# A change to a kernel

A Trainium2 kernel in raw Bass. Each change is traced through the code before it is run; then its result is given, and at the end why.

## The inputs

The reference program's inputs, by name, type and shape:

~~~text
x: float32 [6250, 256]
src: int32 [200000]
dst: int32 [200000]
edge_weight: float32 [200000]
L0_gnn_weight: float32 [256, 256]
L0_gnn_bias: float32 [256]
L0_mix_Wq: float32 [256, 256]
L0_mix_bq: float32 [256]
L0_mix_Wk: float32 [256, 256]
L0_mix_bk: float32 [256]
L0_mix_Wv: float32 [256, 256]
L0_mix_bv: float32 [256]
L0_mix_Wo: float32 [256, 256]
L0_mix_bo: float32 [256]
L0_mix_W1: float32 [256, 1024]
L0_mix_b1: float32 [1024]
L0_mix_W2: float32 [1024, 256]
L0_mix_b2: float32 [256]
L0_mix_ln1_g: float32 [256]
L0_mix_ln1_b: float32 [256]
L0_mix_ln2_g: float32 [256]
L0_mix_ln2_b: float32 [256]
L0_ffn_gamma: float32 [256]
L0_ffn_beta: float32 [256]
L0_ffn_Wr: float32 [256, 8]
L0_ffn_br: float32 [8]
L0_ffn_W1: float32 [8, 256, 512]
L0_ffn_b1: float32 [8, 512]
L0_ffn_W2: float32 [8, 512, 256]
L0_ffn_b2: float32 [8, 256]
~~~

## The kernel

This version passes the check below. Parts that the changes do not touch are left out, as marked.

~~~python
import concourse.bass as bass
from concourse import mybir
from contextlib import ExitStack
F32 = mybir.dt.float32
BF16 = mybir.dt.bfloat16
F16 = mybir.dt.float16
F32R = mybir.dt.float32r
I32 = mybir.dt.int32
I16 = mybir.dt.int16
U32 = mybir.dt.uint32
ALU = mybir.AluOpType
ACT = mybir.ActivationFunctionType
AX = mybir.AxisListType.X
ds = bass.ds
P = 128
N = 6250
NE = 200000
D = 256
KC = D // P
# ... lines 20 to 23 left out
E = 8
H = 512
HC = H // P
EPS = 1e-5
NB = -(-N // P)
# ... lines 29 to 37 left out
BATCH = JT * CH
NQ = -(-(EDGE_COLS + 1) // BATCH)
ECP = NQ * BATCH
PAIRS = NQ // 2
assert NQ == 2 * PAIRS and PAIRS == FULL + 2
NOWHERE = 60 * P
KEPT = 10
RUN = 16
KP = 104
NF = 4
RECW = NF
MARK = 0x20002000
LOW_BITS = 0x1FFF9FFF
assert (JT * P + NB * (RUN - 1)) // RUN <= KP
DUP = JT
MROWS = NB + DUP
assert MROWS == 56
ROOM = STREAMS * (RUN - 1)
HALF = 8
UNITS = HALF // 2
NG = (NE + NB * (ROOM + P - 1)) // P
STEPS_G = -(-NG // HALF)
NG = STEPS_G * HALF
ROWS = 4
HOTS = 3
AHEAD_HOT = HOTS - 1
AHEAD_LOW = AHEAD_HOT + 1
WIN = 8
NWIN = -(-STEPS_G // WIN)
NPART = 4
WT = WIN * HALF
FIRST = 2 * HALF
NSLOT = NG * P
assert NG % NPART == 0 and NG // NPART <= 512
ZERO_DMAS = 14
assert NSLOT * RECW % (P * ZERO_DMAS) == 0
ZW0 = NSLOT * RECW // (P * ZERO_DMAS)
DUMP = 2048
ZEROS = 400
assert KP * RUN <= DUMP
KV_LAST = (NB - 1) * 5 // 6
# ... lines 79 to 84 stand in the diff
def kv_at(s):
    return [b for b in range(NB) if kv_step(b) == s]
def local(g, s):
    return s - (BEGIN + g * EVERY)
TOPK = 2
PT = 2 * P
CAP = NB * P + PT
NPAIR = (TOPK * NB * P + E * (PT - 1)) // PT
ZW = D + E + 4
TOK = D + E
RING = 5
AHEAD = RING - 1
STEP = 4
LEAD = 4
STEPS = FULL + 2 - LEAD
LAST = STEPS * STEP
ZB = 3
assert TOPK * GB * P == STEP * PT
assert TOPK * GB * P * (STEPS + LEAD - 2) - E * (PT - 1) > PT * (LAST - 1)
assert LAST < NPAIR <= P
def wait(eng, sem, value, passed=None):
    eng.wait_ge(sem, value)
def wait_apart(eng, sem, value, passed):
    eng.wait_ge(sem, value)
    eng.sem_inc(passed, 1)
class Chain:
    def __init__(self, eng, sem, passed=None):
        self.eng, self.sem, self.base, self.off, self.k, self.passed = eng, sem, 0, 0, 0, passed
    def __call__(self, ins, apart=False):
        self.k += 1
        ins.then_inc(self.sem, 1)
        (wait_apart if apart else wait)(self.eng, self.sem, self.off + (self.base + self.k), self.passed)
    def later(self, ins):
        self.k += 1
        ins.then_inc(self.sem, 1)
    def turn(self, i, per):
        self.base, self.off, self.k = self.base + self.k, i * per, 0
    def end_turn(self, per):
        assert self.k == per, (self.k, per)
    def after(self, turns, per):
        self.base, self.off, self.k = self.base + turns * per, 0, 0
# ... lines 126 to 148 left out
def program(nc, x, src, dst, edge_weight, gnn_w, gnn_b, Wq, bq, Wk, bk, Wv, bv, Wo, bo,
            W1, b1, W2, b2, ln1_g, ln1_b, ln2_g, ln2_b, gamma, beta, Wr, br, eW1, eb1, eW2, eb2, out):
    support = nc.dram_tensor("support", (NB * P, D), F32).ap()
# ... lines 152 to 156 left out
    with ctx:
        def sem(name):
            return ctx.enter_context(nc.semaphore(name))
        def alloc(stack, name, shape, dt=F32):
            return stack.enter_context(nc.sbuf_tensor(name, shape, dt))
# ... lines 162 to 165 left out
        b1_cols = alloc(ctx, "b1_cols", [P, E, HC])
        ps = [ctx.enter_context(nc.psum_tensor(f"ps{i}", [P, 512], F32)) for i in range(8)]
        early = ExitStack()
        wg_sb = alloc(early, "wg_sb", [P, KC, D])
# ... lines 170 to 199 left out
        before = alloc(sorting, "before", [P, JT, JT, CH], BF16)
# ... lines 201 to 212 left out
        piece = alloc(sorting, "piece", [P, JT, P, CH], BF16)
        spread = alloc(sorting, "spread", [P, JT, RUN, NF, CH], BF16)
        onehot = [alloc(sorting, f"onehot{k}", [P, JT, NB, CH], BF16) for k in range(2)]
        place = alloc(sorting, "place", [P, JT, RUN, CH], BF16)
        same = alloc(sorting, "same", [P, JT, JT, CH], BF16)
        rec = [alloc(sorting, f"rec{k}", [P, CH, RUN, RECW], BF16) for k in range(2)]
        st_pos = [alloc(sorting, f"st_pos{k}", [P, CH], I32) for k in range(2)]
        tot = alloc(sorting, "tot", [P, STREAMS, NB])
        gcount = alloc(sorting, "gcount", [P, NB])
        gint = alloc(sorting, "gint", [P, NB], I32)
        runs = alloc(sorting, "runs", [P, STREAMS, NB + 1])
        runs_i = alloc(sorting, "runs_i", [P, 3, STREAMS, NB + 1], I32)
        runs_h = alloc(sorting, "runs_h", [P, 2, STREAMS, NB + 1], F16)
        nrun = alloc(sorting, "nrun", [P, CH, NB + 1], F32)
        first = alloc(sorting, "first", [P, CH, NB + 1])
        shift = alloc(sorting, "shift", [P, CH, NB + 1])
        reach = alloc(sorting, "reach", [P, CH, NB + 1])
        top_shift = alloc(sorting, "top_shift", [P, CH])
        rank = alloc(sorting, "rank", [P, NB, CH], F16)
        pos_i = alloc(sorting, "pos_i", [P, BATCH], I32)
        low_i = alloc(sorting, "low_i", [P, BATCH], I32)
        low_b = alloc(sorting, "low_b", [P, BATCH], BF16)
        high_b = alloc(sorting, "high_b", [P, BATCH], BF16)
        xin = alloc(sorting, "xin", [P, GB, D])
        xn1 = alloc(sorting, "xn1", [P, GB, D])
        xnT1 = alloc(sorting, "xnT1", [P, KC, GB * P])
        shift1 = alloc(sorting, "shift1", [P, GB])
        sup_sb = alloc(sorting, "sup_sb", [P, GB, D])
        tally = alloc(sorting, "tally", [P, NQ * CH, NB], F16)
        flags = alloc(sorting, "flags", [P, KEPT, JT * NB * CH], BF16)
        blank = alloc(sorting, "blank", [P, ZW0 // RECW, RECW], BF16)
        sorting.close()
        dest_i = alloc(early, "dest_i", [P, NG], I32)
        raws = [alloc(early, f"raws{a}", [P, WT, RECW], BF16) for a in range(2)]
        t_bits = alloc(early, "t_bits", [P, 3, WT], I32)
        t_dst = [alloc(early, f"t_dst{a}", [P, WT], I32) for a in range(2)]
        t_low = [alloc(early, f"t_low{a}", [P, WT], BF16) for a in range(2)]
        t_w = [alloc(early, f"t_w{a}", [P, WT]) for a in range(2)]
        rows = [alloc(early, f"rows{h}", [P, HALF, D]) for h in range(ROWS)]
        hot = [alloc(early, f"hot{h}", [P, HALF, P]) for h in range(HOTS)]
# ... lines 253 to 259 stand in the diff
        xb2 = alloc(early, "xb2", [P, GB, D])
        xnT = alloc(early, "xnT", [P, KC, GB * P])
        qneg = alloc(early, "qneg", [P, KC, GB * P])
        qphi = alloc(early, "qphi", [P, KC, GB * P])
        attnT = xnT
        tmp = qneg[:, :, :].rearrange("p c n -> p (c n)").rearrange("p (t d) -> p t d", d=D)
        fin = alloc(early, "fin", [P, GB, D])
        h1 = alloc(early, "h1", [P, GB, D])
        hT = xnT
        uT = alloc(early, "uT", [P, FC, GB * P])
        iota_g = uT[:, 0:4, :].rearrange("p a n -> p (a n)")[:, 0:NG]
        gflags = uT[:, 4:8, :].rearrange("p a n -> p (a n)")[:, 0:NG]
        kraw, kneg, krelu, kphi = tmp[:, 0:2, :], tmp[:, 2:4, :], fin[:, 0:2, :], fin[:, 2:4, :]
        vaug = h1[:, :, :].rearrange("p t d -> p (t d)")[:, 0:2 * KC * (P + 4)].rearrange("p (a c e) -> p a c e", a=2, c=KC)
        R = alloc(early, "R", [P, NB + 1, D])
        early.close()
        late = ExitStack()
        work = alloc(late, "work", [P, 5, GB * D])
        lrow_b = alloc(late, "lrow_b", [P, 2, D])
        router_f = alloc(late, "router_f", [P, KC, E])
        br_b = alloc(late, "br_b", [P, E])
        tri_l = alloc(late, "tri_l", [P, P])
        tok_all = alloc(late, "tok_all", [P, NB], I32)
        part_col = alloc(late, "part_col", [P, 1])
        first_row = alloc(late, "first_row", [P, E])
        empty = alloc(late, "empty", [P, 2, ZW])
        zx = [alloc(late, f"zx{r}", [P, GB, ZW]) for r in range(ZB)]
        zT = alloc(late, "zT", [P, KC, GB * P])
        lstats = alloc(late, "lstats", [P, GB, 6])
        lmv = alloc(late, "lmv", [P, 2, GB, 2])
        lrs = alloc(late, "lrs", [P, 2, GB])
        logit = alloc(late, "logit", [P, GB, E])
        top = alloc(late, "top", [P, GB, 8])
        topi = alloc(late, "topi", [P, GB, 8], U32)
        topf = alloc(late, "topf", [P, GB, 2])
        gw = alloc(late, "gw", [P, GB, 4])
        chosen = alloc(late, "chosen", [P, TOPK, GB, E])
        either = alloc(late, "either", [P, GB, E])
        share = alloc(late, "share", [P, TOPK, GB, E])
        run = alloc(late, "run", [P, GB + 1, E])
        rowpos = alloc(late, "rowpos", [P, GB, E])
        pick = share
        posf = alloc(late, "posf", [P, TOPK, GB])
        pos_r = [alloc(late, f"pos_r{r}", [P, TOPK, GB], I32) for r in range(ZB)]
        tail_f = alloc(late, "tail_f", [P, E])
        tail_i = alloc(late, "tail_i", [P, E], I32)
        filled_i = alloc(late, "filled_i", [P, E], I32)
        taken = alloc(late, "taken", [P, E])
        ends = alloc(late, "ends", [P, E])
        start = alloc(late, "start", [P, E])
        leap = alloc(late, "leap", [P, E])
        past = alloc(late, "past", [P, NPAIR - LAST, E])
        hops = alloc(late, "hops", [P, NPAIR - LAST])
        count_e = alloc(late, "count_e", [P, NPAIR - LAST])
        step_row = alloc(late, "step_row", [P, NPAIR - LAST])
        expert_i = alloc(late, "expert_i", [P, NPAIR], I32)
        row_i = alloc(late, "row_i", [P, NPAIR], I32)
        b1_sel = [alloc(late, f"b1_sel{q}", [P, HC]) for q in range(2)]
        y_w = [alloc(late, f"y_w{q}", [P, 2, D]) for q in range(2)]
        zt = [alloc(late, f"zt{r}", [P, 2, ZW]) for r in range(RING)]
        zt_t = [alloc(late, f"zt_t{q}", [P, KC, PT]) for q in range(2)]
        h_t = [alloc(late, f"h_t{q}", [P, HC, PT]) for q in range(2)]
        w1_sel = [alloc(late, f"w1_sel{q}", [P, KC * H]) for q in range(2)]
        b2_b = alloc(late, "b2_b", [P, E, D])
        below = alloc(late, "below", [P, 435])
        w_all = alloc(late, "w_all", [P, E, 2, HC * D])
        y = [work[:, k, :].rearrange("p (t d) -> p t d", d=D) for k in range(3)]
        xb = [work[:, 3 + k, :].rearrange("p (t d) -> p t d", d=D) for k in range(2)]
        late.close()
        edges_in = sem("edges_in")
        x_in = sem("x_in")
        mixw_in = sem("mixw_in")
        slots_zero = sem("slots_zero")
        consts = sem("consts")
        pool_seq = sem("pool_seq")
# ... lines 335 to 341 stand in the diff
        dst_done = sem("dst_done")
        z_ready = sem("z_ready")
        oh_done = sem("oh_done")
        oh_read = sem("oh_read")
        tot_done = sem("tot_done")
        gspan_done = sem("gspan_done")
        gcol_done = sem("gcol_done")
        idx_done = sem("idx_done")
        t1v_done = sem("t1v_done")
        op_done = sem("op_done")
        sorted_ = sem("sorted")
        rec_done = sem("rec_done")
        var_done = sem("var_done")
        std_done = sem("std_done")
        xn_done = sem("xn_done")
        tr_done = sem("tr_done")
        trc_done = sem("trc_done")
        kv_done = sem("kv_done")
        kraw_done = sem("kraw_done")
        v_read = sem("v_read")
        parted = sem("parted")
        counted = sem("counted")
        tallied = sem("tallied")
        starts_done = sem("starts_done")
        runs_done = sem("runs_done")
        kexp_done = sem("kexp_done")
        kphi_done = sem("kphi_done")
        acc_done = sem("acc_done")
        sup_done = sem("sup_done")
        sup_read = sem("sup_read")
        sup_stored = sem("sup_stored")
        kvacc_done = sem("kvacc_done")
        kvbd_done = sem("kvbd_done")
        iota_done = sem("iota_done")
        flags_done = sem("flags_done")
# ... lines 377 to 382 stand in the diff
        hot_done = sem("hot_done")
        kxn_done = sem("kxn_done")
        ktr_done = sem("ktr_done")
        ktrc_done = sem("ktrc_done")
        scale_done = sem("scale_done")
        summed = sem("summed")
        carried = sem("carried")
        r_zero = sem("r_zero")
        xn2_done = sem("xn2_done")
        xnb_ready = sem("xnb_ready")
        xnb_stored = sem("xnb_stored")
        tr2_done = sem("tr2_done")
        trc2_done = sem("trc2_done")
        q_done = sem("q_done")
        qneg_done = sem("qneg_done")
        qexp_done = sem("qexp_done")
        qphi_done = sem("qphi_done")
        att_done = sem("att_done")
        attn_done = sem("attn_done")
        wo_done = sem("wo_done")
        var1_done = sem("var1_done")
        std1_done = sem("std1_done")
        h1_done = sem("h1_done")
        trh_done = sem("trh_done")
        trhc_done = sem("trhc_done")
        ff1_done = sem("ff1_done")
        relu_done = sem("relu_done")
        ff2_done = sem("ff2_done")
        fin_read = sem("fin_read")
        var2_done = sem("var2_done")
        std2_done = sem("std2_done")
        mix_done = sem("mix_done")
        resid_stored = sem("resid_stored")
        late_in = sem("late_in")
        v_done = sem("v_done")
        var_t = sem("var_t")
        std_t = sem("std_t")
        z_done = sem("z_done")
        zt_done = sem("zt_done")
        ztc_done = sem("ztc_done")
# ... lines 423 to 448 left out
        gathered = [[sem(f"gathered{h}{q}") for q in range(UNITS)] for h in range(ROWS)]
# ... lines 450 to 460 left out
        def flagged(q, k, kept):
            if kept:
                return flags[:, ds(q, 1), :].rearrange("p a (j b c) -> p (a j) b c", b=NB, c=CH)
            return onehot[k][:, :, :, :]
        def converted(s):
            return 1 if s * HALF < FIRST else s // WIN + 2
# ... lines 467 to 470 left out
        def sends_before(g, k):
            return sum(16 * TOPK * blocks(n) for n in range(k, g + 1, ZB))
# ... lines 473 to 476 left out
        def _(sp):
            split = P * EDGE_COLS
            sp.wait_ge(e_ready, 1)
            for buf, a in ((eb[:, :].bitcast(I32), src), (ea[:, :].bitcast(I32), dst), (ec[:, :], edge_weight)):
                sp.dma_start(buf[:, 0:EDGE_COLS], a[0:split].rearrange("(p j) -> p j", p=P)).then_inc(edges_in, 16)
                with nc.allow_non_contiguous_dma(reason="the edges left over, one a partition"):
                    sp.dma_start(buf[0:TAILE, EDGE_COLS:EDGE_COLS + 1], a[split:NE].rearrange("(p j) -> p j", j=1)).then_inc(edges_in, 16)
            def load_x(to, g, nb, done):
                if nb == GB:
                    sp.dma_start(to[:, :, :], x[ds(g * (GB * P), GB * P), :].rearrange("(t p) d -> p t d", p=P)).then_inc(done, 16)
# ... lines 487 to 489 left out
            for w, a in ((wg_sb[:, :, :], gnn_w), (wkv_sb[:, :, 0:D], Wk), (wkv_sb[:, :, D:2 * D], Wv),
# ... lines 491 to 494 left out
            sp.dma_start(bkv_b[:, 0:D], bk.partition_broadcast(P)).then_inc(mixw_in, 16)
            sp.dma_start(bkv_b[:, D:2 * D], bv.partition_broadcast(P)).then_inc(mixw_in, 16)
            with nc.allow_non_contiguous_dma(reason="bias columns, a few kilobytes"):
                sp.dma_start(bq_col[:, :], bq.rearrange("(c p) -> p c", p=P)).then_inc(mixw_in, 16)
                sp.dma_start(b1_col[:, :], b1.rearrange("(c p) -> p c", p=P)).then_inc(mixw_in, 16)
            with sp.Fori(1, FULL) as g:
                sp.wait_ge(xn_done, g)
                load_x(xin, g, GB, x_in)
            sp.wait_ge(xn_done, FULL)
            load_x(xin, FULL, 1, x_in)
            sp.wait_ge(op_done, KEPT)
            sp.wait_ge(oh_read, NQ + KEPT)
            sp.wait_ge(z_ready, 1)
            sp.dma_start(R[:, :, :].rearrange("p a d -> p (a d)").bitcast(BF16).rearrange("p (a w) -> p a w", w=ZEROS),
                         zeros[:, None, :].to_broadcast([P, (NB + 1) * D * 2 // ZEROS, ZEROS])).then_inc(r_zero, 16)
            for s in range(STREAMS):
                sp.wait_ge(scattered[s], SCAT_ALL)
            sp.wait_ge(sup_stored, STORES)
            table = slots[0:NSLOT, :].rearrange("(g p) c -> p g c", p=P)
            def load_slots(w):
                n = min(WT, NG - w * WT)
                if w >= 2:
                    sp.wait_ge(conv_done, w)
                lo = FIRST if w == 0 else 0
                sp.dma_start(raws[w % 2][:, lo:n, :], table[:, w * WT + lo:w * WT + n, :]).then_inc(raw_in[w % 2], 16)
            sp.dma_start(raws[0][:, 0:FIRST, :], table[:, 0:FIRST, :]).then_inc(first_in, 16)
            load_slots(0)
            load_x(xa, 0, GB, xa_in)
            load_slots(1)
            load_x(xf, 0, GB, xf_in)
            with nc.allow_non_contiguous_dma(reason="bias columns, a few kilobytes"):
                for e in range(E):
                    sp.dma_start(b1_cols[:, e, :], eb1[e, :].rearrange("(f p) -> p f", p=P)).then_inc(cols_in, 16)
            def load_rows(to, a, g, done):
                row = g * (GB * P)
                sp.dma_start(to[:, 0:blocks(g), :], a[row:row + blocks(g) * P, :].rearrange("(t p) d -> p t d", p=P)).then_inc(done, 16)
            def load_expert(e):
                for n, (w, chunks) in enumerate(((eW1, KC), (eW2, HC))):
                    sp.dma_start(w_all[:, e, n, :].rearrange("p (c n) -> p c n", c=chunks),
                                 w[e, :, :].rearrange("(c p) n -> p c n", p=P)).then_inc(weights_in, 16)
            def first_tail_loads():
# ... lines 536 to 541 stand in the diff
                    load_rows(y[g], resid, g, y_in[g])
                for k, a in enumerate((gamma, beta)):
                    sp.dma_start(lrow_b[:, k, :], a.partition_broadcast(P)).then_inc(late_in, 16)
                sp.dma_start(br_b[:, :], br.partition_broadcast(P)).then_inc(late_in, 16)
                sp.dma_start(router_f[:, :, :], Wr.rearrange("(c p) n -> p c n", p=P)).then_inc(late_in, 16)
                for e in EARLY:
                    load_expert(e)
            def store_resid(g):
                row = g * (GB * P)
# ... lines 551 to 557 stand in the diff
                        sp.wait_ge(kxn_done, g)
                        load_x(xa, g, blocks(g), xa_in)
                    if b % GB == 0 and g == FULL + 1:
                        sp.wait_ge(kxn_done, g)
                        load_x(xa, 0, GB, xa_in)
                if s % WIN == 2 and s // WIN + 2 < NWIN:
                    load_slots(s // WIN + 2)
                for g in range(FULL + 1):
                    if local(g, s) == -1:
                        row = g * (GB * P)
                        sp.wait_ge(xnb_ready, g + 1)
                        sp.dma_start(xnb[row:row + blocks(g) * P, :].rearrange("(t p) d -> p t d", p=P),
                                     xb2[:, 0:blocks(g), :]).then_inc(xnb_stored, 16)
                        if g < FULL:
                            load_x(xa, g + 1, blocks(g + 1), xa_in)
                    if local(g, s) == 18 and g < FULL:
                        store_resid(g)
                        load_x(xf, g + 1, blocks(g + 1), xf_in)
                if s == LOADED + 1:
                    first_tail_loads()
            store_resid(FULL)
            def store_v(g):
                row = g * (GB * P)
                sp.wait_ge(v_done, g + 1)
                if g < FULL:
                    sp.dma_start(out[row:row + GB * P, :].rearrange("(t p) d -> p t d", p=P),
                                 y[g % 3][:, :, :]).then_inc(v_stored[g % 3], 16)
                else:
                    sp.dma_start(out[row:N, :], y[g % 3][0:LASTN, 0, :]).then_inc(v_stored[g % 3], 16)
            def load_xb(g):
                if g <= FULL:
                    load_rows(xb[g % 2], xnb, g, xb_in[g % 2])
            def load_y(g):
                if g <= FULL:
                    sp.wait_ge(z_done, g - 2)
                    sp.wait_ge(v_stored[g % 3], stores_before(g - 3, g % 3))
                    load_rows(y[g % 3], resid, g, y_in[g % 3])
            store_v(0)
            load_xb(2)
            sp.wait_ge(resid_stored, STORES)
            sp.wait_ge(carried, NG)
# ... lines 599 to 605 left out
            def load_pair(i):
# ... lines 607 to 615 left out
                row = sp.value_load(row_i[0:1, i:i + 1], min_val=0, max_val=E * CAP)
                sp.dma_start(zt[i % RING][:, :, :], routed[ds(row, PT), :].rearrange("(t p) c -> p t c", p=P)).then_inc(zt_in[i % RING], 16)
# ... lines 618 to 633 left out
        def _(pool):
# ... lines 635 to 654 left out
            pool.affine_select(out=ident[:, :], in_=ones[:, :], compare_op=ALU.is_equal, fill=0.0, base=0,
                               pattern=[[-1, P]], channel_multiplier=1)
            pool.iota(iota_k[:, :, :], [[RUN, KP], [0, CH]], base=0, channel_multiplier=0, allow_small_or_imprecise_dtypes=True)
            pool.iota(iota_r[:, :, :], [[1, RUN], [0, CH]], base=0, channel_multiplier=0, allow_small_or_imprecise_dtypes=True)
            pool.memset(before[:, :, :, :], 0.0)
            seq(pool.memset(fresh[:, :, :], 1.0))
            for j in range(1, JT):
                pool.memset(before[:, j, 0:j, :], 1.0)
            pool.memset(fresh[:, :, 0:1], 0.0)
            pool.memset(nrun[:, :, 0:1], 0.0)
            for s in range(STREAMS):
                pool.memset(runs[:, s, NB:NB + 1], float(NSLOT + s * DUMP))
            bv3 = blockones[:, :].rearrange("p (h d) -> p h d", d=DH)
            seq(pool.affine_select(out=bv3, in_=ones[:, :].rearrange("p (h d) -> p h d", d=DH), compare_op=ALU.is_ge,
                                   fill=0.0, base=0, pattern=[[-DH, P // DH], [0, DH]], channel_multiplier=1))
            pool.affine_select(out=bv3, in_=bv3, compare_op=ALU.is_ge, fill=0.0, base=DH - 1,
                               pattern=[[DH, P // DH], [0, DH]], channel_multiplier=-1).then_inc(consts, 1)
            pool.wait_ge(slots_zero, 16 * ZERO_DMAS)
            def scatter(q, k):
                wait_apart(pool, idx_done, q + 1, pool_passed)
                for c in range(CH):
                    s = c % STREAMS
                    if c % (CH // 2) == 0:
                        wait_apart(pool, rec_done, q * 2 + (c // (CH // 2) + 1), pool_passed)
                    if c >= STREAMS or not (isinstance(q, int) and q == 0):
                        wait_apart(pool, scattered[s], q * (16 * CH // STREAMS) + 16 * (c // STREAMS), pool_passed)
                    pool.indirect_dma_start(
                        out=slots, out_offset=bass.IndirectOffsetOnAxis(ap=st_pos[k][0:KP, c:c + 1], axis=0),
                        in_=rec[k][0:KP, c, :, :].rearrange("p r f -> p (r f)"), in_offset=None).then_inc(scattered[s], 16)
            def pair(i, nb, nxt, kept):
                for k in range(2):
                    scatter(i * 2 + k, k)
            over_sort(pool, None, 0, pair)
            for s in range(STREAMS):
                pool.wait_ge(scattered[s], SCAT_ALL)
            pool.wait_ge(sup_stored, STORES)
            pool.memset(nought[:, :], 0.0)
            pool.iota(iota_x[:, :, :], [[1, P], [0, HALF]], base=0, channel_multiplier=0, allow_small_or_imprecise_dtypes=True)
            pool.iota(iota_g, [[1, NG]], base=0, channel_multiplier=0, allow_small_or_imprecise_dtypes=True).then_inc(iota_done, 1)
            for s in range(STEPS_G):
                a, h = s // WIN % 2, s % ROWS
# ... lines 696 to 701 stand in the diff
                    pool.indirect_dma_start(
                        out=rows[h][:, j, :], out_offset=None, in_=support,
                        in_offset=bass.IndirectOffsetOnAxis(ap=t_dst[a][:, col:col + 1], axis=0)).then_inc(gathered[h][j // 2], 16)
            pool.wait_ge(ff2_done, FULL + 1)
            seq(pool.memset(empty[:, :, :], 0.0))
            pool.affine_select(out=tri_l[:, :], in_=ones[:, :], compare_op=ALU.is_gt, fill=0.0, base=0,
                               pattern=[[1, P]], channel_multiplier=-1)
            for t in range(2):
                pool.iota(empty[:, t, TOK:TOK + 1].bitcast(I32), [[0, 1]], base=NB * P + t, channel_multiplier=2)
            pool.iota(tok_all[:, :], [[P, NB]], base=0, channel_multiplier=1)
            pool.iota(part_col[:, :], [[0, 1]], base=0, channel_multiplier=2, allow_small_or_imprecise_dtypes=True)
            seq(pool.iota(first_row[:, :], [[CAP, E]], base=0, channel_multiplier=0, allow_small_or_imprecise_dtypes=True))
            pool.sem_inc(const_l, 1)
            pool.dma_start(routed[E * CAP:E * CAP + PT, :].rearrange("(t p) c -> p t c", p=P), empty[:, :, :]).then_inc(empty_in, 16)
            def send(g, first, last):
                pool.wait_ge(place_done, g + 1)
                for n in range(first, min(last, TOPK * blocks(g))):
                    j, m = n // TOPK, n % TOPK
                    pool.indirect_dma_start(
                        out=routed, out_offset=bass.IndirectOffsetOnAxis(ap=pos_r[g % ZB][:, m, j:j + 1], axis=0),
                        in_=zx[g % ZB][:, j, :], in_offset=None).then_inc(z_sent[g % ZB], 16)
            def send_tails(first, last):
                pool.wait_ge(tail_done, 1)
                for e in range(first, last):
                    pool.indirect_dma_start(
                        out=routed, out_offset=bass.IndirectOffsetOnAxis(ap=tail_i[:, e:e + 1], axis=0),
                        in_=empty[:, :, :].rearrange("p t c -> p (t c)"), in_offset=None).then_inc(tail_sent, 16)
            def add_pair(i):
                if i % STEP == 0 and i <= LAST:
                    for k in range(3):
                        pool.wait_ge(v_stored[k], stores_before(needed(i // STEP), k))
                if i == 0:
                    pool.wait_ge(empty_in, 16)
                if i:
                    pool.wait_ge(y_added, 32 * i)
                pool.wait_ge(y_done, i + 1)
                for t in range(2):
                    pool.indirect_dma_start(
                        out=out, out_offset=bass.IndirectOffsetOnAxis(ap=zt[i % RING][:, t, TOK:TOK + 1].bitcast(I32), axis=0),
                        in_=y_w[i % 2][:, t, :], in_offset=None, bounds_check=N - 1, oob_is_err=False,
# ... lines 742 to 760 left out
        def _(pe):
# ... lines 762 to 767 left out
            def sum_tally(q):
                pe.wait_ge(tallied, q + 1)
                pe.matmul(counts, lhsT=ident_h[:, :], rhs=tally[:, ds(q * CH, CH), :].rearrange("p c b -> p (c b)"),
# ... lines 771 to 806 left out
            def next_runs(q):
                for c in range(0, CH, STREAMS):
                    last = pe.matmul(begins[:, :, 0:NB], lhsT=ident_h[:, :], rhs=tally[:, ds(q * CH - (CH - c), CH), :],
# ... lines 810 to 834 left out
            def products(i, j):
                if j == 0:
                    pe.wait_ge(trc_done, i + 1)
                if j >= 2 or not (isinstance(i, int) and i == 0):
                    pe.wait_ge(sup_read, i * GB + (j - 1))
                for c in range(KC):
                    last = pe.matmul(ps[5 + j % 2][:, 0:D], lhsT=xnT1[:, c, j * P:(j + 1) * P], rhs=wg_sb[:, c, :],
                                     start=(c == 0), stop=(c == KC - 1))
                last.then_inc(sup_done, 1)
            def turn(i, nb):
                pe.wait_ge(xn_done, i + 1)
                if not (isinstance(i, int) and i == 0):
                    pe.wait_ge(trc_done, i)
                transposes(nb, xn1, (4, 7), tr_done)
            def pair(i, nb, nxt, kept):
                ranks(i * 2 + 1, 1, kept >= 1)
                if nb > 1:
                    products(i, 1)
                    products(i, 2)
                    products(i, 3)
                sort(i * 2, 0)
                if nb or nxt:
                    ranks(i * 2 + 2, 0, kept == 2)
                if nxt:
                    turn(i + 1, nxt)
                sort(i * 2 + 1, 1, (0,))
                if nxt:
                    products(i + 1, 0)
                sort(i * 2 + 1, 1, (1,))
            pe.wait_ge(mixw_in, 16 * MIXW_DMAS)
            ranks(0, 0, True)
            turn(0, GB)
            products(0, 0)
            over_sort(pe, None, 0, pair)
            pe.wait_ge(flags_done, 1)
            for k in range(NPART):
                w = NG // NPART
                last = pe.matmul(ps[k][:, 0:w], lhsT=ones[0:NB, :], rhs=gflags[0:NB, k * w:(k + 1) * w], start=True, stop=True)
            last.then_inc(flags_summed, 1)
            pe.wait_ge(dest_done, 1)
            def sum_half(s):
# ... lines 876 to 886 stand in the diff
                pe.wait_ge(kxn_done, g + 1)
                if g:
                    pe.wait_ge(ktrc_done, g)
                transposes(blocks(g), xn, (4, 5), ktr_done)
            def key_value(b):
                g, j = b // GB, b % GB
                pe.wait_ge(ktrc_done, g + 1)
                if b:
                    pe.wait_ge(kraw_done, b)
                    pe.wait_ge(v_read, b)
                for c in range(KC):
                    last = pe.matmul(ps[6][:, :], lhsT=xnT[:, c, j * P:(j + 1) * P], rhs=wkv_sb[:, c, :],
                                     start=(c == 0), stop=(c == KC - 1))
                last.then_inc(kv_done, 1)
            def accumulate(b):
                n = P if b < NB - 1 else LASTN
                pe.wait_ge(kphi_done, b + 1)
                for c in range(KC):
                    last = pe.matmul(ps[7][:, c * (P + 4):c * (P + 4) + P + 1], lhsT=kphi[0:n, b % 2, c * P:(c + 1) * P],
                                     rhs=vaug[0:n, b % 2, c, 0:P + 1], start=False, stop=False, skip_group_check=True)
                last.then_inc(acc_done, 1)
            def query(n, nb):
                T = nb * P
                pe.wait_ge(trc2_done, n + 1)
                for hh in range(KC):
                    for c in range(KC):
                        last = pe.matmul(ps[4 + hh][:, 0:T], lhsT=wq_sb[:, c, hh * P:(hh + 1) * P], rhs=xnT[:, c, 0:T],
                                         start=(c == 0), stop=(c == KC - 1))
                last.then_inc(q_done, 1)
            def attention(n, nb, prev):
                T = nb * P
                pe.wait_ge(qphi_done, n + 1)
                if n == 0:
                    pe.wait_ge(kvbd_done, 1)
                if prev:
                    pe.wait_ge(fin_read, n)
                for hh in range(KC):
                    pe.matmul(ps[6 + hh][:, 0:T], lhsT=kvbd[:, hh, :], rhs=qphi[:, hh, 0:T], start=True, stop=True)
                    last = pe.matmul(ps[4 + hh][:, 0:T], lhsT=ksel[:, hh, :], rhs=qphi[:, hh, 0:T], start=True, stop=True)
                last.then_inc(att_done, 1)
# ... lines 927 to 954 left out
            for s in range(STEPS_G):
# ... lines 956 to 992 left out
            def turned(g, nb):
# ... lines 994 to 1005 left out
            def ranked(g, nb):
                pe.wait_ge(mask_done, g + 1)
                row = either[:, 0:nb, :].rearrange("p t e -> p (t e)")
                pe.matmul(ps[7][:, 0:nb * E], lhsT=tri_l[:, :], rhs=row, start=True, stop=True)
                pe.matmul(ps[7][:, GB * E:(GB + nb) * E], lhsT=ones[:, :], rhs=row, start=True, stop=True).then_inc(rank_done, 1)
            pe.wait_ge(late_in, 16 * LATE_DMAS)
            pe.wait_ge(const_l, 1)
            turned(0, GB)
            routes(0, GB)
            turned(1, GB)
# ... lines 1016 to 1018 left out
            turned(2, GB)
            routes(2, GB)
            ranked(2, GB)
            turned(3, GB)
# ... lines 1023 to 1031 left out
            def up(i):
# ... lines 1033 to 1035 left out
                e = pe.value_load(expert_i[0:1, i:i + 1], min_val=0, max_val=E - 1)
# ... lines 1037 to 1048 left out
            def down(i, e):
# ... lines 1050 to 1052 left out
                for t in range(2):
                    for f in range(HC):
                        last = pe.matmul(ps[3][:, t * D:(t + 1) * D], lhsT=h_t[q][:, f, t * P:(t + 1) * P],
                                         rhs=w_all[:, ds(e, 1), 1, f * D:(f + 1) * D].rearrange("p e n -> p (e n)"),
                                         start=(f == 0), stop=(f == HC - 1))
# ... lines 1058 to 1060 left out
            for i in range(NPAIR + 1):
# ... lines 1062 to 1070 left out
                if j == 1 and n <= FULL:
                    turned(n, blocks(n))
# ... lines 1073 to 1076 left out
        def _(act):
# ... lines 1078 to 1107 left out
            def count(q):
                if not (isinstance(q, int) and q == 0):
                    act.wait_ge(t1v_done, q)
                act.activation(nrun[:, :, 1:NB + 1], tally[:, ds(q * CH, CH), :], ACT.Copy,
# ... lines 1112 to 1114 left out
            def take(i, j, nb):
# ... lines 1116 to 1119 left out
                if j == nb - 1:
                    act.wait_ge(sup_read, i * GB + nb)
                    act.dma_start(support[ds(i * (GB * P), nb * P), :].rearrange("(t p) d -> p t d", p=P),
# ... lines 1123 to 1158 left out
            def weigh_edges(s):
                a, h, o = s // WIN % 2, s % 2, s % HOTS
                act.wait_ge(is_low_done, s + 1)
                act.wait_ge(conv_done, converted(s))
                if s >= HOTS:
                    act.wait_ge(summed, (s - HOTS + 1) * UNITS)
                for k in range(HALF):
                    col = s % WIN * HALF + k
                    last = act.activation(hot[o][:, k, :], is_low[h][:, :, k], ACT.Copy, scale=t_w[a][:, col:col + 1])
# ... lines 1168 to 1178 left out
            for s in range(STEPS_G):
                if s + AHEAD_HOT < STEPS_G:
# ... lines 1181 to 1206 left out
            def turned(g):
# ... lines 1208 to 1221 left out
            turned(0)
            deviation(1)
            odds(0)
            turned(1)
            odds(1)
            deviation(2)
            turned(2)
            deviation(3)
            odds(2)
            turned(3)
# ... lines 1232 to 1248 left out
            def take_up(i):
# ... lines 1250 to 1252 left out
                e = act.value_load(expert_i[0:1, i:i + 1], min_val=0, max_val=E - 1)
                if i >= 2:
                    act.wait_ge(up_done, (i - 1) * 2)
                act.activation(w1_sel[q][:, :], w_all[:, ds(e, 1), 0, :].rearrange("p e n -> p (e n)"), ACT.Copy).then_inc(w1_done, 1)
# ... lines 1257 to 1260 left out
            for i in range(NPAIR):
# ... lines 1262 to 1269 left out
                if j == 1 and n <= FULL:
                    turned(n)
# ... lines 1272 to 1276 left out
        def _(dve):
            seq = Chain(dve, dve_seq, dve_passed)
            srci, dsti, shifted = [e[:, :].bitcast(I32) for e in (eb, ea, ed)]
# ... lines 1280 to 1284 left out
            weight = ec[:, :].bitcast(I32)
# ... lines 1286 to 1300 left out
            def flag(q, k, n, kept=False):
                if not kept:
                    dve.wait_ge(oh_read, n - 1)
                dve.tensor_tensor(out=flagged(q, k, kept),
                                  in0=bkt[:, ds(q * BATCH, BATCH)].rearrange("p (j c) -> p j c", c=CH)[:, :, None, :].to_broadcast([P, JT, NB, CH]),
# ... lines 1306 to 1351 left out
            def position(q, k, kept):
                b3 = bkt[:, ds(q * BATCH, BATCH)].rearrange("p (j c) -> p j c", c=CH)
# ... lines 1354 to 1365 left out
                with nc.allow_low_precision(reason="whole numbers below 2048"):
# ... lines 1367 to 1371 left out
            def spread_out(q, k):
# ... lines 1373 to 1379 left out
                dve.tensor_tensor(out=spread[:, :, :, :, :].rearrange("p j r f c -> p (j r) f c"),
                                  in0=place[:, :, :, :].rearrange("p j r c -> p (j r) c")[:, :, None, :].to_broadcast([P, JT * RUN, NF, CH]),
                                  in1=fields[:, ds(q * JT, JT), :, :].rearrange("p j f c -> p j (f c)")[:, :, None, :].to_broadcast([P, JT, RUN, NF * CH]),
                                  op=ALU.mult).then_inc(op_done, 1)
            def moments(source, nb, m, done):
                for j in range(nb):
                    last = dve.bn_stats(out=stats[:, j, :], in_=source[:, j, :])
                seq(last, apart=True)
# ... lines 1388 to 1390 left out
            def normalise(i, nb):
                dve.wait_ge(std_done, i + 1)
                seq(dve.reciprocal(out=frs[:, 0:nb], in_=frs[:, 0:nb]))
                dve.tensor_copy(out=mv[:, ds(i * GB, nb), :], in_=fmv[:, 0:nb, :])
                dve.tensor_copy(out=rstd[:, ds(i * GB, nb)], in_=frs[:, 0:nb])
# ... lines 1396 to 1434 left out
            def wide(row, nb):
                return row_b[:, row:row + 1, :].to_broadcast([P, nb, D])
            def convert(w, lo=0, hi=WT):
                a, n = w % 2, min(hi, NG - w * WT)
                words = raws[a][:, :, :].rearrange("p t c -> p (t c)").bitcast(I32).rearrange("p (t c) -> p t c", c=2)
                w_word, word = words[:, lo:n, 0], words[:, lo:n, 1]
                bits = [t_bits[:, k, lo:n] for k in range(3)]
                weight = t_w[a][:, lo:n].bitcast(I32)
                if w == 0 and lo == 0:
# ... lines 1444 to 1446 left out
                if w >= 2:
                    dve.wait_ge(hot_done, (w - 1) * WIN)
                dve.tensor_scalar(out=t_dst[a][:, lo:n], in0=word, scalar1=16, scalar2=0x1FFF, op0=ALU.logical_shift_right,
                                  op1=ALU.bitwise_and).then_inc(dst_done, 1)
# ... lines 1451 to 1454 left out
                dve.tensor_copy(out=t_low[a][:, lo:n], in_=bits[0])
# ... lines 1456 to 1458 left out
            def select(s):
                a, h = s // WIN % 2, s % 2
                if s >= 2:
                    dve.wait_ge(hot_done, s - 1)
                col = s % WIN * HALF
                dve.tensor_tensor(out=is_low[h][:, :, :], in0=iota_x[:, :, :],
                                  in1=t_low[a][:, None, col:col + HALF].to_broadcast([P, P, HALF]), op=ALU.is_equal).then_inc(is_low_done, 1)
            def carry_on(s):
                _, where = nc.values_load_multi_w_load_instructions(
                    dest_i[0:1, s * HALF:(s + 1) * HALF], [mybir.EngineType.DVE], min_val=0, max_val=NB,
                    skip_runtime_bounds_check_because="a sum over NB rows of flags that are 0 or 1")
                for q in range(UNITS):
                    for t in range(2):
                        g = s * HALF + q * 2 + t
                        there = R[:, ds(where[q * 2 + t], 1), :].rearrange("p a d -> p (a d)")
                        if g:
                            dve.wait_ge(carried, g)
                        if t == 0:
                            dve.wait_ge(summed, s * UNITS + q + 1)
# ... lines 1478 to 1576 left out
            for s in range(STEPS_G):
                if s + AHEAD_LOW < STEPS_G:
                    select(s + AHEAD_LOW)
                carry_on(s)
                if s % WIN == 1 and s // WIN + 1 < NWIN:
                    convert(s // WIN + 1)
# ... lines 1583 to 1626 left out
            def spread_of(g):
# ... lines 1628 to 1631 left out
                seq(last, apart=True)
# ... lines 1633 to 1652 left out
            def prefer(n):
                nb = blocks(n)
                dve.wait_ge(logit_done, n + 1)
                seq(dve.tensor_tensor(out=logit[:, 0:nb, :], in0=ps[6][:, 0:nb * E].rearrange("p (t e) -> p t e", e=E),
                                      in1=br_b[:, None, :].to_broadcast([P, nb, E]), op=ALU.add), apart=True)
                for j in range(nb):
                    last = dve.max(out=top[:, j, :], in_=logit[:, j, :])
                seq(last, apart=True)
# ... lines 1661 to 1673 left out
            def weigh_shares(n):
# ... lines 1675 to 1684 left out
                dve.tensor_copy(out=z[:, 0:nb, TOK].bitcast(I32), in_=tok_all[:, n * GB:n * GB + nb])
# ... lines 1686 to 1759 left out
            def choose(i):
# ... lines 1761 to 1763 left out
                e = dve.value_load(expert_i[0:1, i:i + 1], min_val=0, max_val=E - 1)
                if i >= 2:
                    dve.wait_ge(gelu_done, i * 2 - 2)
                dve.tensor_copy(out=b1_sel[q][:, :], in_=b1_cols[:, ds(e, 1), :].rearrange("p e f -> p (e f)")).then_inc(picked, 1)
                return e
            def weigh(i, e):
# ... lines 1770 to 1773 left out
                seq(dve.tensor_tensor(out=y_w[q][:, :, :], in0=ps[3][:, :].rearrange("p (t d) -> p t d", d=D),
                                      in1=b2_b[:, ds(e, 1), :].to_broadcast([P, 2, D]), op=ALU.add))
                for t in range(2):
                    last = dve.tensor_scalar(out=y_w[q][:, t, :], in0=y_w[q][:, t, :], scalar1=zt[i % RING][:, t, D:D + E][:, ds(e, 1)],
# ... lines 1778 to 1827 left out
~~~

## The check

Each version is built for the chip and then run in the instruction-level simulator with its race detector on. The run must end, and the outputs must be finite and agree with the reference within bounds. A version can fail by a data race, a semaphore race, a deadlock, NaN or inf, wrong values, a read of memory that it has not written, or a refusal by the build. The simulator fills memory that was never written with NaN and refuses most reads of bytes that still belong to an earlier tile.

## Change 1, to the kernel above

~~~diff
--- before.py
+++ after.py
@@ -79,6 +79,10 @@
 BEGIN = KV_LAST + 2
 EVERY = 12
 LOADED = BEGIN + FULL * EVERY + 12
+SP_STEPS = [s for s in range(2 * WIN - 1, LOADED, WIN)]
+ROWS_STEP = P // WIN
+def by_sp(s, j):
+    return s in SP_STEPS and j == HALF - 1
 assert BEGIN + FULL * EVERY + 16 < STEPS_G
 def kv_step(b):
     return b * 5 // 6
@@ -253,7 +257,8 @@
         is_low = [alloc(early, f"is_low{h}", [P, P, HALF], BF16) for h in range(2)]
         iota_x = alloc(early, "iota_x", [P, P, HALF], BF16)
         nought = alloc(early, "nought", [P, 2 * (P + 4)])
-        apart = alloc(early, "apart", [P, 432 - E * HC])
+        apart = alloc(early, "apart", [P, 432 - E * HC - P])
+        row_names = alloc(early, "row_names", [P, P], I32)
         xa = alloc(early, "xa", [P, GB, D])
         xf = alloc(early, "xf", [P, GB, D])
         xn = alloc(early, "xn", [P, GB, D])
@@ -335,7 +340,6 @@
         dve_seq = sem("dve_seq")
         pool_passed = sem("pool_passed")
         dve_passed = sem("dve_passed")
-        sp_passed = sem("sp_passed")
         e_ready = sem("e_ready")
         words_done = sem("words_done")
         fields_done = sem("fields_done")
@@ -377,6 +381,8 @@
         flags_summed = sem("flags_summed")
         dest_done = sem("dest_done")
         xa_in = sem("xa_in")
+        names_in = sem("names_in")
+        sp_rows = [sem(f"sp_rows{k}") for k in range(2)]
         xf_in = sem("xf_in")
         conv_done = sem("conv_done")
         is_low_done = sem("is_low_done")
@@ -536,6 +542,7 @@
                 sp.wait_ge(ff2_done, FULL + 1)
                 sp.wait_ge(xnb_stored, STORES)
                 sp.wait_ge(resid_stored, 16 * FULL)
+                sp.wait_ge(summed, (SP_STEPS[-1] + 1) * UNITS)
                 for g in range(3):
                     if g < 2:
                         load_rows(xb[g], xnb, g, xb_in[g])
@@ -551,7 +558,26 @@
                 sp.wait_ge(mix_done, g + 1)
                 sp.dma_start(resid[row:row + blocks(g) * P, :].rearrange("(t p) d -> p t d", p=P),
                              fin[:, 0:blocks(g), :]).then_inc(resid_stored, 16)
+            def fetch_rows(s):
+                w, part = (s + 5) // WIN, (s + 5) % WIN
+                use = w * WIN + WIN - 1
+                if use not in SP_STEPS:
+                    return
+                if part == 0:
+                    sp.wait_ge(dst_done, w + 2)
+                    with nc.allow_non_contiguous_dma(reason="128 row numbers, turned into one row"):
+                        sp.dma_start(row_names[0:1, :], t_dst[w % 2][:, WT - 1:WT]).then_inc(names_in, 16)
+                    sp.wait_ge(names_in, 16 * (w - SP_STEPS[0] // WIN + 1))
+                    if use - 2 * WIN in SP_STEPS:
+                        sp.wait_ge(summed, (use - 2 * WIN + 1) * UNITS)
+                for lo in range(part * ROWS_STEP, (part + 1) * ROWS_STEP, HALF):
+                    _, which = nc.values_load_multi_w_load_instructions(
+                        row_names[0:1, lo:lo + HALF], [mybir.EngineType.SP], min_val=0, max_val=NB * P - 1,
+                        skip_runtime_bounds_check_because="row numbers that the gather takes as they are")
+                    for r in range(HALF):
+                        sp.dma_start(wg_sb[lo + r:lo + r + 1, w % 2, :], support[ds(which[r], 1), :]).then_inc(sp_rows[w % 2], 16)
             for s in range(STEPS_G + 2):
+                fetch_rows(s)
                 for b in kv_at(s):
                     g = b // GB + 1
                     if b % GB == 0 and g <= FULL:
@@ -696,6 +722,8 @@
                 if s % WIN == 0 or s * HALF == FIRST:
                     pool.wait_ge(dst_done, converted(s))
                 for j in range(HALF):
+                    if by_sp(s, j):
+                        continue
                     if j % 2 == 0 and s >= ROWS:
                         pool.wait_ge(summed, (s - ROWS) * UNITS + j // 2 + 1)
                     col = s % WIN * HALF + j
@@ -876,11 +904,15 @@
                 h, o = s % ROWS, s % HOTS
                 pe.wait_ge(hot_done, s + 1)
                 for q in range(UNITS):
-                    pe.wait_ge(gathered[h][q], (s // ROWS + 1) * 32)
+                    pe.wait_ge(gathered[h][q], (s // ROWS + 1) * 32 - 16 * sum(
+                        n % ROWS == h and by_sp(n, q * 2 + 1) for n in range(s + 1)))
+                    if by_sp(s, q * 2 + 1):
+                        pe.wait_ge(sp_rows[s // WIN % 2], 16 * P * (SP_STEPS.index(s) // 2 + 1))
                     if s:
                         pe.wait_ge(carried, (s - 1) * HALF + (q + 1) * 2)
                     for t in range(2):
-                        last = pe.matmul(ps[q][:, t * D:(t + 1) * D], lhsT=hot[o][:, q * 2 + t, :], rhs=rows[h][:, q * 2 + t, :],
+                        last = pe.matmul(ps[q][:, t * D:(t + 1) * D], lhsT=hot[o][:, q * 2 + t, :],
+                                         rhs=wg_sb[:, s // WIN % 2, :] if by_sp(s, q * 2 + t) else rows[h][:, q * 2 + t, :],
                                          start=True, stop=True)
                     last.then_inc(summed, 1)
             def turn_keys(g):
~~~

### Trace

1. The diff, hunk by hunk.
   - Constants `SP_STEPS`, `ROWS_STEP` and `by_sp`.
   - `apart` loses P floats and `row_names` [P, P] I32 takes their place.
   - Semaphore `sp_passed` goes; `names_in` and `sp_rows[0..1]` come.
   - `first_tail_loads` gains a wait on `summed`.
   - SP gains `fetch_rows(s)`: it reads `t_dst` column 63 and row numbers, and writes `wg_sb[:, w % 2, :]`.
   - Pool skips the gather at `by_sp(s, j)`.
   - PE changes its `gathered` count, waits on `sp_rows`, and takes `rhs` from `wg_sb`.

2. Numbers. `KV_LAST` = 48*5//6 = 40 and `BEGIN` = 42. With NB = 49, GB = 4 and FULL = 12 (the last group has one block), `LOADED` = 42 + 144 + 12 = 198. `SP_STEPS` is 15, 23, ..., 191, which is 23 steps. `ROWS_STEP` = 16. Each is the last step of windows 1 to 23, and j = 7 gives column 7*8+7 = 63 = WT-1, the column that SP reads.

3. Space. `row_names` takes 512 bytes per partition and `apart` gives back 128 floats, 512 bytes. Its width is 432 - 32 - 128 = 272, still positive. Later buffers keep their addresses.

4. Loop indices of `fetch_rows`. At s = 0..2, w = 0 and use = 7, so it returns. At s = 3, w = 1, part = 0, use = 15. Parts 0..7 run over s = 3..10, each with lo in two chunks of 8, so rows 0..127 are all covered. A middle window, w = 12, runs at s = 91..98 for use 103. The last, w = 23, runs at s = 179..186 for use 191. Window 24 has use 199, not in the list.

5. Is `t_dst[w % 2]` ready at `dst_done >= w + 2`? `converted(s)` puts window 1 at 3 and window 2 at 4, so w + 2 is exactly window w's conversion. The increment is attached to the `tensor_scalar` that writes `t_dst`. Ready.

6. Can `convert(w + 2)` overwrite column 63 under the names DMA? `convert(3)` runs in DVE step 17 after `carry_on(17)`, which waited for `summed` of step 17. PE passed step 15 only after `sp_rows[1]` reached 2048. Those DMAs were issued after SP's `names_in` wait. The chain closes it.

7. `names_in`. The wait is 16*(w - 1 + 1) = 16w: 16 at w = 1, 368 at w = 23. One DMA per window, each fully waited, so no later increment can fill an earlier wait. The next names DMA overwrites `row_names` after 16 SP register loads whose values already addressed the previous DMAs on the same sequencer.

8. Is the names transfer legal? Source is [P, 1] over partitions through dim 0, destination [1, P] within partition 0. Both partitions come from dim 0, as the Trainium skill's DMA page requires. Both name 128 elements of 4 bytes, and the block permits non-contiguity. Whether the builder minds the differing shapes is not shown; this remains a residual risk.

9. Who wrote `wg_sb` and who still reads it? `products` reads it as weights. Each `sup_done` leads to the support store, and SP executes `sp.wait_ge(sup_stored, STORES)` before its step loop. So all products are over. The same wait makes `support` complete in DRAM before the row reads. Lines 170 to 199 are left out, so an unseen alias cannot be checked.

10. Double buffering. For w = 3 (use 31), SP first waits `summed >= (15 + 1) * 4 = 64`, which is PE finished with step 15, the previous reader of half 1. For w = 1 and 2, use - 16 is outside the list and the halves are free. For w = 23 it waits for step 175: 704. PE reads `s // WIN % 2`: step 15 gives 1, the half written. Covered.

11. `sp_rows` counts. 128 DMAs of 16 give 2048 per window. Step 15: index 0, wait 2048 on half 1. Step 23: index 1, 2048 on half 0. Step 31: index 2, 4096 on half 1. Step 191: index 22, 12*2048 = 24576. Windows 1, 3, ..., 23 are twelve, so it agrees. The next batch on a semaphore is issued only after `summed` for the previous use, so every wait takes the full total. The Trainium skill does not say what maximum a semaphore holds.

12. `gathered`. All SP steps are 3 mod 4, so h = 3; j = 7 is q = 3. At s = 15 the base is 4*32 = 128, less 16 = 112. Steps 3, 7 and 11 give 96, and j = 6 gives 16: 112. At s = 19 the wait is 160 - 16 = 144, and 112 + 32 = 144. For q < 3, `by_sp` is false and nothing is subtracted. The skipped j is odd, so the Pool wait held under `j % 2 == 0` survives at j = 6, and it covers both halves of the pair.

13. Does the new blocking of SP close a cycle? SP at s = 8w - 5 waits for DVE's convert in step 8w - 7 and for PE step 8w - 9. PE and DVE up to 8w - 7 need `sp_rows` only of windows already issued. Raw slots for window w were requested at SP step 8(w-2)+2, earlier. The xa reload for group 0 is at SP step 40; the preceding block is at 35, needing DVE step 33 only. A `load_x(xf, ...)` at local 18 is step 60 + 12g, at most one step after a block, which needs DVE at local 3 of the next group. The exact use of xf is in left-out lines.

14. The other direction: PE at step use needs SP through use - 5. SP waits there on `xnb_ready` at local -1 and `mix_done` at local 18, leaving DVE and PE at least until local 4 and 23. `conv_done` and `kxn_done` have similar slack. No printed line closes a cycle.

15. Tail overlay. `work` begins `late` as `wg_sb` begins `early`, so `load_rows(y[0], ...)` overwrites `wg_sb`. `first_tail_loads` now waits `summed >= 192 * 4 = 768`, the completion of step 191. `row_names` is last read by SP at s = 186, before step 199. Other late writers follow `ff2_done` of the final group. Whether PE's group-12 ff2 comes after step 191 is unprinted, though local 12 at step 198 suggests it does, and PE at 191 follows all SP loads.

16. Row values and operands. `t_dst` holds support rows as the gather takes them; the maximum row 6271 lies in the 6272-row table. `wg_sb` half is F32 [P, 256], like `rows`. A dynamic DRAM source on SP already occurs in `load_pair`. `sp_passed` has no printed use.

17. Weighing. The riskiest new access is the SP write into `wg_sb[:, w % 2, :]`, closed by `sp.wait_ge(summed, (use - 2 * WIN + 1) * UNITS)` and, for the tail, by the wait to 768. What is left is builder acceptance of the column-to-row DMA, the size of 24576, and unprinted phase placement. The forecast is a pass.

Verdict before the run: it passes the check (chance of passing: 76 in 100).

### Result

The version passed the check. It also gave the right result on a Trainium2 chip.

## Why change 1 passed

A near version read memory that it had not written, or went out of bounds:

~~~text
RuntimeError: Attempt to read data for sbuf tensor wg_sb (id: 11) accessed memory that's potentially conflicting with
  - work (line 165, 
~~~

From that version to this one:

~~~diff
--- before.py
+++ after.py
@@ -80,9 +80,9 @@
 EVERY = 12
 LOADED = BEGIN + FULL * EVERY + 12
-assert BEGIN + FULL * EVERY + 16 < STEPS_G
-SP_STEPS = [s for s in range(2 * WIN - 1, STEPS_G, WIN)]
+SP_STEPS = [s for s in range(2 * WIN - 1, LOADED, WIN)]
 ROWS_STEP = P // WIN
 def by_sp(s, j):
     return s in SP_STEPS and j == HALF - 1
+assert BEGIN + FULL * EVERY + 16 < STEPS_G
 def kv_step(b):
     return b * 5 // 6
@@ -543,4 +543,5 @@
                 sp.wait_ge(xnb_stored, STORES)
                 sp.wait_ge(resid_stored, 16 * FULL)
+                sp.wait_ge(summed, (SP_STEPS[-1] + 1) * UNITS)
                 for g in range(3):
                     if g < 2:
~~~

`wg_sb` is the first buffer of the early layout and `work` the first of the late one. `y[0]` is a view of `work`, so `load_rows(y[g], resid, g, y_in[g])` in `first_tail_loads` rewrites bytes that the new matmul reads through `wg_sb[:, s // WIN % 2, :]`. SP calls `first_tail_loads` at `s == LOADED + 1`, which is 199.

The near version let `SP_STEPS` run to `STEPS_G`. The assert puts `STEPS_G` above 202, so step 199 was in the list: its rows were fetched at SP steps 187 to 194 and read by PE at step 199. The tail loads waited for `ff2_done`, `xnb_stored` and `resid_stored`, none of which is a count of that matmul. The message refuses a read of `wg_sb` whose bytes conflict with `work`; the reader is likely PE's step-199 matmul, since the text names only the tensors.

Here `range(2 * WIN - 1, LOADED, WIN)` ends at 191, and `sp.wait_ge(summed, (SP_STEPS[-1] + 1) * UNITS)` waits for 768. That is the completion of step 191's last matmul, so no read of `wg_sb` is left when `work` is written. The rule comes from the code's two layouts and the message: a reused address may be written only after its old tensor's last read. Either edit alone is not run.

The trace in hindsight. Step 15 decided it: it found the overlay and the wait to 768, and the near version's message confirms the overlap.

Step 13, "at most one step after a block", is false for odd groups: step 72 comes five steps after the block at 67. "needs DVE at local 3 of the next group" then fails too: that block needs DVE step 65, local -1 of group 2. Step 7, "16 SP register loads", is false: 16 calls load 128 values per window.

The pass settles the builder's acceptance of the column-to-row DMA, the count 24576, and that the checked run has no deadlock; the chip result was also right. Steps 9, 13, 14 and 15 leaned partly on left-out lines.

To carry over. When a buffer of an early layout gets a new late reader, compare its last read with the first write of the buffer that reuses its address, and require a wait that covers that last read, such as one on that reader's own completion count.
